# A change to a kernel

A Trainium2 kernel in Tile. Each change is traced through the code before it is run; then its result is given, and at the end why.

## The inputs

The reference program's inputs, by name, type and shape:

~~~text
L0_attn_x: float32 [4, 1024, 256]
L0_attn_W_xproj: float32 [130, 256]
L0_attn_dt_bias: float32 [2]
L0_attn_A_log: float32 [2]
L0_attn_D: float32 [2]
L0_ffn_w1: float32 [256, 1024]
L0_ffn_b1: float32 [1024]
L0_ffn_w2: float32 [1024, 256]
L0_ffn_b2: float32 [256]
L1_attn_Wqkv: float32 [256, 768]
L1_attn_bqkv: float32 [768]
L1_attn_Wout: float32 [256, 256]
L1_attn_bout: float32 [256]
L1_attn_omega: float32 [2, 16, 16, 32]
L1_attn_quad_nodes: float32 [2]
L1_attn_quad_weights: float32 [2]
L1_ffn_router_w: float32 [8, 256]
L1_ffn_expert_bias: float32 [8]
L1_ffn_w1: float32 [8, 512, 256]
L1_ffn_w3: float32 [8, 512, 256]
L1_ffn_w2: float32 [8, 256, 512]
L1_ffn_sw1: float32 [2, 512, 256]
L1_ffn_sw3: float32 [2, 512, 256]
L1_ffn_sw2: float32 [2, 256, 512]
~~~

## The kernel

This version passes the check below. Parts that the changes do not touch are left out, as marked.

~~~python
from contextlib import ExitStack
from types import SimpleNamespace
import numpy as np
import concourse.bass as bass
import concourse.tile as tile
from concourse import mybir
from concourse._compat import with_exitstack
from concourse.masks import make_identity, make_lower_triangular, make_upper_triangular
F32 = mybir.dt.float32
I32 = mybir.dt.int32
AF = mybir.ActivationFunctionType
ALU = mybir.AluOpType
AX = mybir.AxisListType
NO_SYNC = mybir.DependencyInfo(mybir.DependencyClass.NoSync, mybir.DependencyReason.DATA)
P = 128
NB, T, D = 4, 1024, 256
TB = 512
NT = TB // P
NBLK = NB * T // TB
KC = D // P
NST, NH1 = 64, 2
HID0 = 1024
NH, HD, NF = 16, 16, 64
VW = 32
NE, NSH, HID = 8, 2, 512
NTOK = NB * T
NSLOT = (2 * NTOK + NE * (P - 1)) // P
LN_EPS = 1e-5
CLIP_LO = float(np.exp(-20.0))
_VEC = {}
# ... lines 31 to 36 left out
NVEC = _at
NVEC0 = _VEC["bqkv"].start
def _later(name):
    return slice(_VEC[name].start - NVEC0, _VEC[name].stop - NVEC0)
NCOL = HID0 // P + 2
PSUM_BANKS = (2, 2, 4)
@with_exitstack
def two_layers(ctx: ExitStack, tc: tile.TileContext, x, vecs, cols, wx, w1, w2, wqkv, wout, om, rw, moe, out):
    nc = tc.nc
    const = ctx.enter_context(tc.tile_pool(name="const", bufs=1))
    dram = ctx.enter_context(tc.tile_pool(name="dram", bufs=1, space=bass.MemoryType.DRAM))
    xp = ctx.enter_context(tc.tile_pool(name="xp", bufs=1))
    sm = ctx.enter_context(tc.tile_pool(name="sm", bufs=2))
    psum = [
        ctx.enter_context(tc.tile_pool(name=f"psum{n}", bufs=bufs, space=bass.MemoryType.PSUM))
        for n, bufs in enumerate(PSUM_BANKS)
    ]
    def bank(name, n):
        return psum[n].tile([P, 512], F32, tag="bank", name=name)
    xv = x.rearrange("b (n c p) d -> (b n) p c d", c=NT, p=P)
    xs = [xp.tile([P, NT, D], F32, tag=f"x{i}", name=f"x{i}") for i in range(NBLK)]
    l0_pool = tc.tile_pool(name="l0", bufs=1, side="right")
    wk0 = l0_pool.__enter__()
    wx_sb = wk0.tile([P, KC, 2 + 2 * NST], F32, name="wx_sb")
    vec0 = wk0.tile([P, NVEC0], F32, name="vec0")
    w1_sb = wk0.tile([P, KC, HID0], F32, name="w1_sb")
    w2_sb = wk0.tile([P, HID0 // P, D], F32, name="w2_sb")
    att_pool = tc.tile_pool(name="att", bufs=1)
    wka = att_pool.__enter__()
    wqkv_sb = wka.tile([P, KC, 3 * D], F32, name="wqkv_sb")
    wout_sb = wka.tile([P, KC, D], F32, name="wout_sb")
    om_sb = wka.tile([P, 2, P], F32, name="om_sb")
    vec = const.tile([P, NVEC - NVEC0], F32, name="vec")
    col = const.tile([P, NCOL], F32, name="col")
    rw_sb = const.tile([P, KC, NE], F32, name="rw_sb")
# ... lines 72 to 81 left out
    nc.sync.dma_start(out=wout_sb, in_=wout)
    nc.sync.dma_start(out=rw_sb, in_=rw)
    for i in range(2, NBLK):
        nc.sync.dma_start(out=xs[i], in_=xv[i])
    ident = const.tile([P, P], F32, name="ident")
    make_identity(nc, ident)
    mask_le = const.tile([P, P], F32, name="mask_le")
    make_upper_triangular(nc, mask_le)
    mask_gt = const.tile([P, P], F32, name="mask_gt")
    make_lower_triangular(nc, mask_gt, diag=False)
    ones = const.tile([P, P], F32, name="ones")
    nc.gpsimd.memset(ones, 1.0)
    mask_lt = const.tile([P, P], F32, name="mask_lt")
    make_upper_triangular(nc, mask_lt, diag=False)
    rev = const.tile([P, NE], F32, name="rev")
    for e in range(NE):
        nc.gpsimd.memset(rev[:, e : e + 1], float(NE - e))
    xg = dram.tile([NSLOT * P, D], F32, name="xg")
    yg = dram.tile([NSLOT * P, D], F32, name="yg")
    hot = const.tile([P, 2, NTOK // P, NE], F32, name="hot")
    wgt = const.tile([P, 2, NTOK // P], F32, name="wgt")
    ahead = const.tile([P, NTOK // P + 1, NE], F32, name="ahead")
    nc.gpsimd.memset(ahead[:, 0, :], 0.0)
    slot = const.tile([P, 2, NTOK // P], mybir.dt.int32, name="slot")
    whose = const.tile([1, NSLOT], mybir.dt.int32, name="whose")
    neg_a = const.tile([P, NH1], F32, name="neg_a")
    nc.scalar.activation(neg_a, vec0[:, _VEC["A_log"]], AF.Exp)
    nc.vector.tensor_scalar_mul(neg_a, neg_a, -1.0)
    d_plus = const.tile([P, NH1], F32, name="d_plus")
    nc.vector.tensor_scalar_add(d_plus, vec0[:, _VEC["D"]], 1.0)
    def rsqrt(v, shape, tag):
        r = sm.tile(shape, F32, tag=f"{tag}_r", name=f"{tag}_r")
        s = sm.tile(shape, F32, tag=f"{tag}_s", name=f"{tag}_s")
        nc.vector.tensor_single_scalar(s.bitcast(I32), v.bitcast(I32), 1, ALU.logical_shift_right)
        nc.vector.tensor_scalar(r.bitcast(I32), s.bitcast(I32), -1.0, float(0x5F3759DF), ALU.mult, ALU.add)
        for _ in range(3):
            nc.vector.scalar_tensor_tensor(s, r, -0.5, r, ALU.mult, ALU.mult)
            nc.vector.tensor_mul(s, s, v)
            nc.vector.scalar_tensor_tensor(r, s, 1.5, r, ALU.add, ALU.mult)
        return r
    def transposed(t, i, tiles, n, engines):
        width = len(tiles) * P
        engines = list(engines)
        for c0 in range(0, KC, 512 // width):
            chunks = range(c0, min(KC, c0 + 512 // width))
            ps = bank(f"ps_t{t.name}_{c0}", n)
            at = 0
            for c in chunks:
                for j in tiles:
                    nc.tensor.transpose(ps[:, at : at + P], xs[i][:, j, c * P : (c + 1) * P], ident)
                    at += P
            engines.pop(0)(t[:, c0 : chunks[-1] + 1, :].rearrange("p c t -> p (c t)"), ps[:, :at])
        return t
    def layernorm(i):
        st = sm.tile([P, NT, 6], F32, tag="ln_st", name=f"ln_st{i}")
        mv = sm.tile([P, NT, 2], F32, tag="ln_mv", name=f"ln_mv{i}")
        v = sm.tile([P, NT], F32, tag="ln_v", name=f"ln_v{i}")
        for j in range(NT):
            nc.vector.bn_stats(st[:, j, :], xs[i][:, j, :])
            nc.vector.bn_aggr(mv[:, j, :], st[:, j, :])
        nc.vector.tensor_scalar_add(v, mv[:, :, 1], LN_EPS)
        r = rsqrt(v, [P, NT], "ln")
        for j in range(NT):
            nc.vector.tensor_scalar(
                xs[i][:, j, :], xs[i][:, j, :], mv[:, j, 0:1], r[:, j : j + 1], ALU.subtract, ALU.mult
            )
    tasks = []
    class Task:
        def __init__(self, run, cost, rank, after=(), pool=None, banks=0, hold=1.5):
            self.run, self.cost, self.rank, self.after = run, cost, rank, [d for d in after if d[0] is not None]
            self.pool, self.banks, self.hold, self.end = pool, banks, hold, None
            tasks.append(self)
# ... lines 154 to 174 left out
    states = [None] * NB
    ssd_end, ffn_end, proj_end, tail_end = {}, {}, {}, {}
    def ssd_block(i, wk):
        x_i = xs[i]
        v = SimpleNamespace(am={}, bs={}, wt={}, y={})
        def small(tag):
            return sm.tile([P, NT, NH1], F32, tag=f"ssd_{tag}", name=f"ssd_{tag}{i}")
        def turn_x():
            v.xt = wk.tile([P, KC, TB], F32, tag="xt", name=f"xt{i}")
            transposed(v.xt, i, range(NT), 0, (nc.vector.tensor_copy, nc.scalar.copy))
            v.bcT = wk.tile([NST, 2, TB], F32, tag="bcT", name=f"bcT{i}", bufs=2)
        def project(s):
            ps = bank(f"ps_bc{i}_{s}", 0)
            for k in range(KC):
                nc.tensor.matmul(
                    ps[:NST, :],
                    wx_sb[:, k, NH1 + s * NST : NH1 + (s + 1) * NST],
                    v.xt[:, k, :],
                    start=(k == 0),
                    stop=(k == KC - 1),
                )
            nc.scalar.copy(v.bcT[:, s, :], ps[:NST, :])
        def steps():
            ps = bank(f"ps_dtb{i}", 0).rearrange("p (j n) -> p j n", j=NT)
# ... lines 199 to 207 left out
            dtb = v.dtb = wk.tile([P, NT, NH1 + NST], F32, tag="dtb", name=f"dtb{i}", bufs=2)
            nc.scalar.copy(dtb, ps[:, :, : NH1 + NST])
            z, e, w, w2, q, dt, a = v.chain = [small(t) for t in ("z", "e", "w", "w2", "q", "dt", "a")]
            bias = vec0[:, _VEC["dt_bias"]].unsqueeze(1).to_broadcast([P, NT, NH1])
# ... lines 212 to 219 left out
            for n in (15.0, 13.0, 11.0, 9.0, 7.0, 5.0, 3.0):
                nc.vector.scalar_tensor_tensor(q, q, 1.0 / n, w2, ALU.add, ALU.mult)
            nc.vector.scalar_tensor_tensor(q, q, 1.0, w, ALU.add, ALU.mult)
            nc.vector.tensor_scalar_max(z, z, 0.0)
            nc.vector.scalar_tensor_tensor(dt, q, 2.0, z, ALU.mult, ALU.add)
            nc.vector.tensor_mul(a, dt, neg_a.unsqueeze(1).to_broadcast([P, NT, NH1]))
        def sums():
            dt, a = v.chain[5:]
            ps = bank(f"ps_cum{i}", 0)
            af = a.rearrange("p j h -> p (j h)")
            n8 = NT * NH1
            for s, m in enumerate((mask_le, mask_gt, ones)):
                nc.tensor.matmul(ps[:, s * n8 : (s + 1) * n8], m, af, start=True, stop=True)
            ex = v.ex = sm.tile([P, 3, NT, NH1], F32, tag="ssd_ex", name=f"ssd_ex{i}")
            nc.scalar.activation(ex.rearrange("p s j h -> p (s j h)"), ps[:, : 3 * n8], AF.Exp)
            dts = v.dts = small("dts")
            nc.vector.tensor_mul(dts, dt, ex[:, 1])
            shade(0)
        def shade(j):
            v.am[j] = wk.tile([P, NH1, P], F32, tag="am", name=f"am{i}_{j}", bufs=2)
            v.bs[j] = wk.tile([P, NH1, NST], F32, tag="bs", name=f"bs{i}_{j}", bufs=2)
            for h in range(NH1):
                nc.gpsimd.tensor_scalar_mul(v.am[j][:, h, :], mask_gt, v.chain[6][:, j, h : h + 1])
            for h in range(NH1):
                nc.gpsimd.tensor_scalar_mul(v.bs[j][:, h, :], v.dtb[:, j, NH1:], v.dts[:, j, h : h + 1])
        def weights(j):
            tok = slice(j * P, (j + 1) * P)
# ... lines 247 to 250 left out
            sc = wk.tile([P, P], F32, tag="sc", name=f"sc{i}_{j}", bufs=2)
            dec = wk.tile([P, NH1, P], F32, tag="dec", name=f"dec{i}_{j}", bufs=2)
            nc.scalar.activation(dec.rearrange("p h l -> p (h l)"), ps[:, P : (1 + NH1) * P], AF.Exp)
            nc.vector.tensor_mul(sc, ps[:, :P], mask_le)
            v.wt[j] = wk.tile([P, NH1, P], F32, tag="wt", name=f"wt{i}_{j}", bufs=2)
# ... lines 256 to 261 left out
        def outputs(j):
            state = states[i // 2]
            tok = slice(j * P, (j + 1) * P)
            first = i % 2 == 0 and j == 0
            ps_y = bank(f"ps_y{i}_{j}", 0)
            for h in range(NH1):
                nc.tensor.matmul(
                    ps_y[:, h * P : (h + 1) * P],
                    v.wt[j][:, h, :],
                    x_i[:, j, h * P : (h + 1) * P],
                    start=True,
                    stop=True,
                )
            if not first:
                nc.tensor.matmul(
                    ps_y[:, D : 2 * D], v.bcT[:, 1, tok], state.rearrange("n h p -> n (h p)"), start=True, stop=True
                )
            v.y[j] = ps_y
        def advance(j):
            state = states[i // 2]
            first, last = i % 2 == 0 and j == 0, i % 2 == 1 and j == NT - 1
            if not last:
# ... lines 284 to 292 left out
                new = wk.tile([NST, NH1, P], F32, tag="state", name=f"state{i}_{j}", bufs=2)
                if first:
                    nc.vector.tensor_copy(new.rearrange("n h p -> n (h p)"), ps_s[:NST, :D])
                else:
                    for h in range(NH1):
                        nc.vector.scalar_tensor_tensor(
# ... lines 299 to 302 left out
                            ALU.mult,
                            ALU.add,
                        )
                states[i // 2] = new
            ps_y = v.y[j]
            for h in range(NH1):
                xh = x_i[:, j, h * P : (h + 1) * P]
                nc.vector.scalar_tensor_tensor(
                    xh, xh, d_plus[:, h : h + 1], ps_y[:, h * P : (h + 1) * P], ALU.mult, ALU.add
                )
                if not first:
                    nc.vector.scalar_tensor_tensor(
                        xh, ps_y[:, D + h * P : D + (h + 1) * P], v.ex[:, 0, j, h : h + 1], xh, ALU.mult, ALU.add
                    )
            if j == NT - 1:
                layernorm(i)
        r = i
        t_x = Task(turn_x, 0.9, r, [(ssd_end.get(i - 1), 0.0)], 0, 2)
        t_b = Task(lambda: project(0), 1.8, r + 0.1, [(t_x, 1.7)], 0, 1)
        t_c = Task(lambda: project(1), 1.8, r + 0.2, [(t_x, 1.7)], 0, 1)
        t_d = Task(steps, 1.8, r + 0.05, [(t_x, 1.7)], 0, 1)
        t_u = Task(sums, 0.7, r + 0.3, [(t_d, 6.5)], 0, 1, 1.0)
        t_s = None
        for j in range(NT):
            s = r + 0.3 + 0.15 * j
            t_w = Task(lambda j=j: weights(j), 0.7, s, [(t_c, 1.5), (t_b, 1.5), (t_u, 4.0), (t_s, 0.0)], 0, 1, 2.0)
            t_y = Task(lambda j=j: outputs(j), 0.9, s + 0.1, [(t_w, 2.8), (t_s, 1.5), (ssd_end.get(i - 1), 1.5)], 0, 1, 2.5)
            t_s = Task(lambda j=j: advance(j), 0.5, s + 0.1, [(t_y, 0.0)], 0, 1, 1.5)
        ssd_end[i] = t_s
    def ffn_block(i, wk):
        v = SimpleNamespace(ps=None)
        def turn_x():
            v.xT = wk.tile([P, KC, TB], F32, tag="xT", name=f"xT{i}")
            transposed(v.xT, i, range(NT), 1, (nc.vector.tensor_copy, nc.scalar.copy))
            v.hT = wk.tile([P, HID0 // P, TB], F32, tag="hT", name=f"hT{i}")
        def hidden(ms):
            for m in ms:
                ps = bank(f"ps_h{i}_{m}", 1)
                for k in range(KC):
                    nc.tensor.matmul(
                        ps, w1_sb[:, k, m * P : (m + 1) * P], v.xT[:, k, :], start=(k == 0), stop=(k == KC - 1)
                    )
                nc.scalar.activation(v.hT[:, m, :], ps, AF.Gelu, bias=col[:, m : m + 1])
        def outputs(j):
            if j == 0:
                b2 = vec0[:, _VEC["b2"]].unsqueeze(1).to_broadcast([P, NT, D])
                nc.gpsimd.tensor_add(xs[i], xs[i], b2)
            if j % 2 == 0:
                v.ps = bank(f"ps_f{i}_{j}", 1).rearrange("p (s d) -> p s d", s=2)
            for m in range(HID0 // P):
                nc.tensor.matmul(
                    v.ps[:, j % 2, :],
                    v.hT[:, m, j * P : (j + 1) * P],
                    w2_sb[:, m, :],
                    start=(m == 0),
                    stop=(m == HID0 // P - 1),
                )
            if j % 2 == 1:
                nc.vector.tensor_add(xs[i][:, j - 1 : j + 1, :], v.ps, xs[i][:, j - 1 : j + 1, :])
            if j == NT - 1:
                layernorm(i)
        r = i + 1.4
        last = Task(turn_x, 0.9, r, [(ssd_end[i], 10.0), (ffn_end.get(i - 1), 0.0)], 1, 2)
        wait = 1.7
        for n in range(2):
            last = Task(lambda n=n: hidden(range(4 * n, 4 * n + 4)), 7.0, r + 0.25 * n, [(last, wait)], 1, 2, 1.0)
            wait = 0.0
        wait = 1.2
        for j in range(NT):
            last = Task(lambda j=j: outputs(j), 3.5, r + 0.5 + 0.12 * j, [(last, wait)], 1, (j + 1) % 2, 1.5)
            wait = 0.0
        ffn_end[i] = last
    front, used_end, feat_end, at_tile = {}, {}, {}, {}
    TH = TB // 2
    NJ = NT // 2
    def attn_front(hb, wk):
        i, j0 = hb // 2, hb % 2 * NJ
        v = SimpleNamespace()
        bq = vec[:, _later("bqkv")]
        def turn_x():
            v.xT = wk.tile([P, KC, TH], F32, tag="xTa", name=f"xTa{hb}", bufs=2)
            transposed(v.xT, i, range(j0, j0 + NJ), 2, (nc.scalar.copy,))
            v.qk = wk.tile([P, NJ, 2 * D], F32, tag="qk", name=f"qk{hb}", bufs=2)
            v.sq = wk.tile([P, NJ, 2 * D], F32, tag="qkT", name=f"sq{hb}", bufs=1)
            v.v1 = wk.tile([P, NJ, NH, VW], F32, tag="v1", name=f"v1{hb}", bufs=2)
            nc.gpsimd.memset(v.v1[:, :, :, HD:], 0.0)
            nc.gpsimd.memset(v.v1[:, :, :, HD : HD + 1], 1.0)
        def project(j):
            ps = bank(f"ps_qk{hb}_{j}", 2)
            for k in range(KC):
                nc.tensor.matmul(
                    ps, v.xT[:, k, j * P : (j + 1) * P], wqkv_sb[:, k, : 2 * D], start=(k == 0), stop=(k == KC - 1)
                )
            nc.vector.tensor_add(v.qk[:, j, :], ps, bq[:, : 2 * D])
            nc.gpsimd.tensor_mul(v.sq[:, j, :], v.qk[:, j, :], v.qk[:, j, :])
            if j < NJ - 1:
                return
            ss = sm.tile([P, NJ * 2 * NH], F32, tag="ss", name=f"ss{hb}")
            nc.vector.tensor_reduce(ss, v.sq.rearrange("p j (h e) -> p (j h) e", e=HD), AX.X, ALU.add)
            nc.vector.tensor_scalar_max(ss, ss, 1e-24)
            rn = rsqrt(ss, [P, NJ * 2 * NH], "qkn").rearrange("p (j h) -> p j h", j=NJ)
            for j in range(NJ):
                qkh = v.qk[:, j, :].rearrange("p (h e) -> p h e", e=HD)
                nc.gpsimd.tensor_mul(qkh, qkh, rn[:, j, :].unsqueeze(2).to_broadcast([P, 2 * NH, HD]))
        def values():
            ps = bank(f"ps_v{hb}", 2).rearrange("p (j d) -> p j d", j=NJ)
            for j in range(NJ):
                for k in range(KC):
                    nc.tensor.matmul(
                        ps[:, j, :],
                        v.xT[:, k, j * P : (j + 1) * P],
                        wqkv_sb[:, k, 2 * D :],
                        start=(k == 0),
                        stop=(k == KC - 1),
                    )
            for j in range(NJ):
                nc.vector.tensor_add(
                    v.v1[:, j, :, :HD],
                    ps[:, j, :].rearrange("p (h e) -> p h e", e=HD),
                    bq[:, 2 * D :].rearrange("p (h e) -> p h e", e=HD),
                )
        def turn_qk(s):
            if s == 1:
                v.qkT = wk.tile([P, 4, TH], F32, tag="qkT", name=f"qkT{hb}", bufs=1)
            ps = bank(f"ps_qkT{hb}_{s}", 2)
            for q in range(2):
                for j in range(NJ):
                    at = (q * NJ + j) * P
                    c = 2 * s + q
                    nc.tensor.transpose(ps[:, at : at + P], v.qk[:, j, c * P : (c + 1) * P], ident)
            nc.scalar.copy(v.qkT[:, 2 * s : 2 * s + 2, :].rearrange("p c t -> p (c t)"), ps)
        def features(s):
            ft = wk.tile([P, 4, 2, TH], F32, tag="qkf", name=f"{'qk'[s]}f{hb}", bufs=4)
            front.setdefault(hb, {})[s] = ft
            front[hb]["v"] = v.v1
            ps = [bank(f"ps_p{hb}_{s}{r}", 2) for r in range(4)]
            for q in range(2):
                for r in range(4):
                    rows = slice(r * 2 * HD, (r + 1) * 2 * HD)
                    nc.tensor.matmul(
                        ps[r][:, q * TH : (q + 1) * TH],
                        om_sb[rows, q, :],
                        v.qkT[rows, 2 * s + q, :],
                        start=True,
                        stop=True,
                    )
            for r in range(4):
                f = ft[:, r].rearrange("p q t -> p (q t)")
                if r % 2 == 0:
                    nc.vector.tensor_scalar(f, ps[r], fcap, ffloor, ALU.min, ALU.max)
                    nc.scalar.activation(f, f, AF.Exp, bias=fbias)
                    if s == 0:
                        nc.gpsimd.tensor_scalar_mul(f, f, csq)
                else:
                    nc.scalar.activation(f, ps[r], AF.Relu, bias=fcap, scale=-1.0)
                    nc.scalar.activation(f, f, AF.Exp, bias=twenty, scale=-1.0)
                    if s == 0:
                        nc.gpsimd.tensor_scalar(f, f, CLIP_LO, csq, ALU.max, ALU.mult)
                    else:
                        nc.vector.tensor_scalar_max(f, f, CLIP_LO)
        r = hb / 2 + 2.0
        used = used_end.get(hb - 2)
        t_x = Task(turn_x, 0.45, r, [(ffn_end[i], 10.0), (used, 0.0), (constants, 0.0)], 2, 1)
        t_q = Task(lambda: project(0), 1.8, r, [(t_x, 1.3)], 2, 1)
        t_q = Task(lambda: project(1), 1.8, r, [(t_q, 0.0), (feat_end.get(hb - 1), 0.0)], 2, 1)
        t_v = Task(values, 1.8, r + 0.1, [(t_x, 1.3)], 2, 1)
        t_k = Task(lambda: turn_qk(1), 0.45, r + 0.2, [(t_q, 9.0)], 2, 1)
        t_q = Task(lambda: turn_qk(0), 0.45, r + 0.2, [(t_k, 0.0)], 2, 1)
        t_k = Task(lambda: features(1), 0.95, r + 0.3, [(t_k, 1.5), (used, 0.0)], 2, 4, 2.5)
        feat_end[hb] = Task(lambda: features(0), 0.95, r + 0.3, [(t_q, 1.5), (t_k, 0.0), (t_v, 0.0)], 2, 4, 2.5)
    def attn_back(hb, wk):
        i, j0 = hb // 2, hb % 2 * NJ
        sc, kt, o, oT = {}, {}, {}, {}
        def scores(j):
            qf, kf = front[hb][0], front[hb][1]
            if j == 0:
                bout = vec[:, _later("bout")].unsqueeze(1).to_broadcast([P, NJ, D])
                nc.gpsimd.tensor_add(xs[i][:, j0 : j0 + NJ, :], xs[i][:, j0 : j0 + NJ, :], bout)
            tok = slice(j * P, (j + 1) * P)
            sc[j] = []
            for q in range(2):
                ps = [bank(f"ps_sc{hb}_{j}_{q}{s}", 2) for s in range(2)]
                for r in range(4):
                    for s in range(2):
                        rows = slice(s * NF, (s + 1) * NF)
                        nc.tensor.matmul(
                            ps[s][:, r * P : (r + 1) * P], kf[rows, r, q, tok], qf[rows, r, q, tok], start=True, stop=True
                        )
                t = wk.tile([P, 8, P], F32, tag="sc", name=f"sc{hb}_{j}_{q}", bufs=2)
                mask = mask_le.unsqueeze(1).to_broadcast([P, 4, P])
                for s in range(2):
                    t_s = t[:, 4 * s : 4 * s + 4, :]
                    ps_s = ps[s].rearrange("p (r t) -> p r t", t=P)
                    if (q, s) == (0, 0):
                        nc.scalar.copy(t_s, ps_s)
                        nc.gpsimd.tensor_mul(t_s, t_s, mask)
                    else:
                        nc.vector.tensor_mul(t_s, ps_s, mask)
                sc[j].append(t)
        def turn_keys(j):
            kf = front[hb][1]
            tok = slice(j * P, (j + 1) * P)
            kt[j] = wk.tile([P, 2, 4 * P], F32, tag="kt", name=f"kt{hb}_{j}", bufs=1)
            for q in range(2):
                ps = bank(f"ps_k{hb}_{j}_{q}", 2)
                for r in range(4):
                    nc.tensor.transpose(ps[:, r * P : (r + 1) * P], kf[:, r, q, tok], ident)
                nc.scalar.copy(kt[j][:, q, :], ps)
        def outputs(j):
            qf, v1 = front[hb][0], front[hb]["v"]
            tok = slice(j * P, (j + 1) * P)
            first = hb % 4 == 0 and j == 0
            ps_o = bank(f"ps_o{hb}_{j}", 2)
            for g in range(4):
                for own in ((True,) if first else (False, True)):
                    for c in range(4):
                        h = 4 * g + c
                        f, s = h // 2, h % 2
                        nc.tensor.matmul(
                            ps_o[c * VW : (c + 1) * VW, g * P : (g + 1) * P],
                            v1[:, j, h, :] if own else kv[:, h, :],
                            sc[j][f // 4][:, 4 * s + f % 4, :] if own else qf[:, f % 4, f // 4, tok],
                            start=first or not own,
                            stop=own,
                        )
            o[j] = wk.tile([P, 4 * P], F32, tag="oraw", name=f"oraw{hb}_{j}", bufs=2)
            nc.scalar.copy(o[j], ps_o)
        def advance(j):
            v1 = front[hb]["v"]
            ps_v = bank(f"ps_s{hb}_{j}", 2)
            for q in range(2):
                for s in range(2):
                    for r in range(4):
                        nc.tensor.matmul(
                            ps_v[r * VW : (r + 1) * VW, (2 * q + s) * NF : (2 * q + s + 1) * NF],
                            v1[:, j, 8 * q + 2 * r + s, :],
                            kt[j][:, q, r * P + s * NF : r * P + (s + 1) * NF],
                            start=True,
# ... lines 541 to 546 left out
        def turn_state(j):
            ps_kv = bank(f"ps_kv{hb}_{j}", 2)
            for q in range(2):
                nc.tensor.transpose(ps_kv[:, q * P : (q + 1) * P], state[:, q * 2 * NF : (q + 1) * 2 * NF], ident)
            for s in range(2):
                rows = slice(s * NF, (s + 1) * NF)
                nc.scalar.copy(
                    kv[rows].rearrange("p (f s) e -> p f s e", s=2)[:, :, s, :],
                    ps_kv[rows, : 2 * P].rearrange("p (f e) -> p f e", e=VW),
                )
        def turn(j):
            ps = bank(f"ps_to{hb}_{j}", 2)
            for g in range(4):
                nc.tensor.transpose(ps[:, g * P : (g + 1) * P], o[j][:, g * P : (g + 1) * P], ident)
            oh = ps.rearrange("p (h e) -> p h e", e=VW)
            den = sm.tile([P, NH], F32, tag="den", name=f"den{hb}_{j}")
            nc.vector.tensor_scalar_max(den.unsqueeze(2), oh[:, :, HD : HD + 1], 1e-6)
            nc.vector.reciprocal(den, den)
            o[j] = wk.tile([P, D], F32, tag="o", name=f"o{hb}_{j}", bufs=2)
            nc.vector.tensor_mul(
                o[j].rearrange("p (h e) -> p h e", e=HD), oh[:, :, :HD], den.unsqueeze(2).to_broadcast([P, NH, HD])
            )
        def turn_back(j):
            ps = bank(f"ps_oT{hb}_{j}", 2)
            for c in range(KC):
                nc.tensor.transpose(ps[:, c * P : (c + 1) * P], o[j][:, c * P : (c + 1) * P], ident)
            oT[j] = wk.tile([P, KC, P], F32, tag="oT", name=f"oT{hb}_{j}", bufs=2)
            nc.scalar.copy(oT[j].rearrange("p c t -> p (c t)"), ps[:, :D])
        def project(j):
            ps = bank(f"ps_w{hb}_{j}", 2)
            for c in range(KC):
                nc.tensor.matmul(ps[:, :D], oT[j][:, c, :], wout_sb[:, c, :], start=(c == 0), stop=(c == KC - 1))
            x_j = xs[i][:, j0 + j, :]
            nc.vector.tensor_add(x_j, ps[:, :D], x_j)
            if hb % 2 == 1 and j == NJ - 1:
                layernorm(i)
        for j in range(NJ):
            n = NJ * hb + j
            r = hb / 2 + 2.4 + 0.25 * j
            before = at_tile.get(n - 1, {})
            far = at_tile.get(n - 2, {})
            last = hb % 4 == 3 and j == NJ - 1
            t_c = Task(lambda j=j: scores(j), 1.8, r, [(feat_end[hb], 7.0), (before.get("o"), 0.0)], 2, 4, 2.0)
            t_k = Task(lambda j=j: turn_keys(j), 0.9, r + 0.01, [(feat_end[hb], 3.0), (before.get("s"), 0.0)], 2, 2)
            t_o = Task(
                lambda j=j: outputs(j), 2.0, r + 0.02, [(t_c, 3.5), (before.get("kv"), 1.5), (far.get("to"), 0.0)], 2, 1, 1.2
            )
            at_tile[n] = dict(o=t_o)
            if not last:
                t_s = at_tile[n]["s"] = Task(lambda j=j: advance(j), 0.5, r + 0.03, [(t_k, 1.8), (before.get("kv"), 0.0)], 2, 1)
                at_tile[n]["kv"] = Task(lambda j=j: turn_state(j), 0.25, r - 0.1, [(t_s, 1.5), (t_o, 0.0)], 2, 1)
            t_t = at_tile[n]["to"] = Task(lambda j=j: turn(j), 0.45, r + 0.04, [(t_o, 1.3), (far.get("oT"), 0.0)], 2, 1, 1.8)
            t_t = at_tile[n]["oT"] = Task(lambda j=j: turn_back(j), 0.25, r, [(t_t, 2.2), (far.get("w"), 0.0)], 2, 1)
            t_w = at_tile[n]["w"] = Task(lambda j=j: project(j), 0.9, r, [(t_t, 1.3)], 2, 1)
        used_end[hb], proj_end[hb] = t_o, t_w
    def attn_tail(i, wk):
        v = SimpleNamespace()
        def turn_x():
            v.xT = wk.tile([P, KC, TB], F32, tag="xTr", name=f"xTr{i}")
            transposed(v.xT, i, range(NT), 2, (nc.scalar.copy, nc.scalar.copy))
        r = i + 3.6
        t_x = Task(turn_x, 0.9, r, [(proj_end[2 * i + 1], 10.0), (tail_end.get(i - 1), 0.0)], 2, 2)
        tail_end[i] = Task(lambda: router(i, v.xT), 1.8, r, [(t_x, 2.0)], 2, 1)
    def router(i, xT):
        shape = [P, NT, NE]
        at = slice(i * NT, (i + 1) * NT)
        def small(tag, width=NE):
            return sm.tile([P, NT, width], F32, tag=f"rt_{tag}", name=f"rt_{tag}{i}")
        ps = bank(f"ps_r{i}", 2)[:, : NT * NE].rearrange("p (j e) -> p j e", e=NE)
        for j in range(NT):
            for k in range(KC):
                nc.tensor.matmul(
                    ps[:, j, :], xT[:, k, j * P : (j + 1) * P], rw_sb[:, k, :], start=(k == 0), stop=(k == KC - 1)
                )
        lg = small("lg")
        nc.vector.tensor_add(lg, ps, vec[:, _later("rb")].unsqueeze(1).to_broadcast(shape))
        revb = rev.unsqueeze(1).to_broadcast(shape)
        tops = []
        for n in range(2):
            m, eq, pos = small(f"m{n}", 1), small(f"eq{n}"), small(f"pos{n}", 1)
            nc.vector.tensor_reduce(m, lg, AX.X, ALU.max)
            nc.vector.tensor_tensor(eq, lg, m.to_broadcast(shape), ALU.is_equal)
            nc.vector.tensor_mul(eq, eq, revb)
            nc.vector.tensor_reduce(pos, eq, AX.X, ALU.max)
            nc.vector.tensor_tensor(hot[:, n, at, :], eq, pos.to_broadcast(shape), ALU.is_equal)
            if n == 0:
                nc.vector.scalar_tensor_tensor(lg, hot[:, 0, at, :], -3.0e38, lg, ALU.mult, ALU.add)
            tops.append(m)
        e, r = small("e", 1), small("r", 1)
        nc.vector.tensor_sub(e, tops[1], tops[0])
        nc.scalar.activation(e, e, AF.Exp)
        nc.vector.tensor_scalar_add(r, e, 1.0)
        nc.vector.reciprocal(wgt[:, 0, at].unsqueeze(2), r)
        nc.vector.tensor_mul(wgt[:, 1, at].unsqueeze(2), e, wgt[:, 0, at].unsqueeze(2))
        sel = small("sel")
        nc.vector.tensor_add(sel, hot[:, 0, at, :], hot[:, 1, at, :])
        for j in range(NT):
            t = i * NT + j
            nc.vector.tensor_add(ahead[:, t + 1, :], ahead[:, t, :], sel[:, j, :])
    def dispatch(wk):
        step128 = wk.tile([P, NTOK // P], F32, name="step128")
        nc.gpsimd.iota(
            step128, [[P, NTOK // P]], base=0, channel_multiplier=0, allow_small_or_imprecise_dtypes=True
        )
        tile_no = wk.tile([1, NSLOT], F32, name="tile_no")
        nc.gpsimd.iota(tile_no, [[1, NSLOT]], base=0, channel_multiplier=0, allow_small_or_imprecise_dtypes=True)
        shape = [P, NTOK // P, NE]
        sel = wk.tile(shape, F32, name="sel")
# ... lines 655 to 658 left out
        ps = bank("ps_n", 2)[:, :NE]
        nc.tensor.matmul(ps, ones, ahead[:, NTOK // P, :], start=True, stop=True)
        n_e = sm.tile([P, NE], F32, name="n_e")
        nc.vector.tensor_copy(n_e, ps)
        full = wk.tile([P, NE, NTOK // P], F32, name="full")
# ... lines 664 to 667 left out
        run = [sm.tile([P, 2 * NE], F32, name=f"run{n}") for n in range(2)]
        for r in run:
            nc.vector.memset(r, 0.0)
        nc.vector.tensor_reduce(run[0][:, NE + 1 :], full[:, : NE - 1, :], AX.X, ALU.add)
        for s, n in enumerate((1, 2, 4)):
            a, b = run[s % 2], run[(s + 1) % 2]
            nc.vector.tensor_add(b[:, NE:], a[:, NE:], a[:, NE - n : 2 * NE - n])
        first = run[1][:, NE:]
        after = wk.tile([1, NSLOT, NE - 1], F32, name="after")
        nc.vector.tensor_tensor(
            after,
            tile_no.unsqueeze(2).to_broadcast([1, NSLOT, NE - 1]),
            first[:1, 1:].unsqueeze(1).to_broadcast([1, NSLOT, NE - 1]),
            ALU.is_ge,
        )
        own = wk.tile([1, NSLOT], F32, name="own")
        nc.vector.tensor_reduce(own, after, AX.X, ALU.add)
        nc.vector.tensor_copy(whose, own)
        base = sm.tile([P, NE], F32, name="base")
        nc.vector.tensor_scalar_mul(base, first, float(P))
        at = wk.tile(shape, F32, name="at")
        nc.vector.tensor_add(at, place.rearrange("p (t e) -> p t e", e=NE), base.unsqueeze(1).to_broadcast(shape))
        for n in range(2):
            mine = wk.tile(shape, F32, tag="mine", name=f"mine{n}", bufs=2)
            nc.vector.tensor_mul(mine, hot[:, n], at)
            sf = wk.tile([P, NTOK // P], F32, tag="sf", name=f"sf{n}", bufs=2)
            nc.vector.tensor_reduce(sf, mine, AX.X, ALU.add)
            nc.vector.tensor_copy(slot[:, n, :], sf)
        for i in range(NBLK):
            for j in range(NT):
                for n in range(2):
                    t = i * NT + j
                    ins = nc.gpsimd.indirect_dma_start(
                        out=xg,
                        out_offset=bass.IndirectOffsetOnAxis(ap=slot[:, n, t : t + 1], axis=0),
# ... lines 703 to 707 left out
    def shared_jobs(blocks, wk, w, n_bank, into=None):
        def hidden(i, n, xT):
            gT = wk.tile([P, HID // P, TB], F32, tag="gT", name=f"gT{n}_{i}", bufs=2)
            for m in range(HID // P):
                ps = [bank(f"ps_g{n}_{i}_{m}_{s}", n_bank[s]) for s in range(2)]
                for s in range(2):
                    for k in range(KC):
                        nc.tensor.matmul(
                            ps[s],
                            w[n][:, 2 * s + k, m * P : (m + 1) * P],
                            xT[:, k, :],
                            start=(k == 0),
                            stop=(k == KC - 1),
                        )
                sl = wk.tile([P, TB], F32, tag="sl", name=f"sl{n}_{i}_{m}", bufs=2)
# ... lines 723 to 748 left out
        for i in blocks:
            xT = wk.tile([P, KC, TB], F32, tag="xTs", name=f"xTs{i}")
            transposed(xT, i, range(NT), n_bank[0], (nc.scalar.copy, nc.vector.tensor_copy))
            yield 1.0
            for n in range(NSH):
                gT = yield from hidden(i, n, xT)
                if due:
                    yield from output(*due)
                due = i, n, gT
        yield from output(*due)
    def slot_tiles(w13, w2, wk):
        xeT, ge, geT, of = {}, {}, {}, {}
        def turn(s):
            xe = wk.tile([P, D], F32, tag="xe", name=f"xe{s}", bufs=4)
            nc.sync.dma_start(out=xe, in_=xg[s * P : (s + 1) * P, :])
            ps = bank(f"ps_xe{s}", 0)
            for c in range(KC):
                nc.tensor.transpose(ps[:, c * P : (c + 1) * P], xe[:, c * P : (c + 1) * P], ident)
            xeT[s] = wk.tile([P, KC, P], F32, tag="xeT", name=f"xeT{s}", bufs=2)
            nc.scalar.copy(xeT[s].rearrange("p c t -> p (c t)"), ps[:, :D])
        def hidden(s):
            e = of[s] = nc.tensor.value_load(whose[:1, s : s + 1], min_val=0, max_val=NE - 1)
# ... lines 771 to 780 left out
            se = wk.tile([P, HID], F32, tag="se", name=f"se{s}", bufs=2)
            nc.scalar.activation(se, pg[0], AF.Silu)
            ge[s] = wk.tile([P, HID], F32, tag="ge", name=f"ge{s}", bufs=2)
            nc.vector.tensor_mul(ge[s], se, pg[1])
        def turn_hidden(s):
            ps = bank(f"ps_gT{s}", 1)
            for m in range(HID // P):
                nc.tensor.transpose(ps[:, m * P : (m + 1) * P], ge[s][:, m * P : (m + 1) * P], ident)
            geT[s] = wk.tile([P, HID // P, P], F32, tag="geT", name=f"geT{s}", bufs=2)
            nc.vector.tensor_copy(geT[s].rearrange("p m t -> p (m t)"), ps)
        def output(s):
# ... lines 792 to 800 left out
            ye = wk.tile([P, D], F32, tag="ye", name=f"ye{s}", bufs=2)
            nc.scalar.copy(ye, ps[:, :D])
            nc.sync.dma_start(out=yg[s * P : (s + 1) * P, :], in_=ye)
        turn(0)
        for s in range(NSLOT):
            hidden(s)
            if s > 0:
                output(s - 1)
            if s < NSLOT - 1:
                turn(s + 1)
            turn_hidden(s)
        output(NSLOT - 1)
    def combine_block(i, wk):
        for j in range(NT):
            t = i * NT + j
            for n in range(2):
                y = wk.tile([P, D], F32, tag="y", name=f"y{t}_{n}", bufs=8)
                nc.gpsimd.indirect_dma_start(
                    out=y,
                    out_offset=None,
# ... lines 821 to 823 left out
                x_j = xs[i][:, j, :]
                nc.vector.scalar_tensor_tensor(x_j, y, wgt[:, n, t : t + 1], x_j, ALU.mult, ALU.add)
        layernorm(i)
        nc.sync.dma_start(out=out.rearrange("b (n c p) d -> (b n) p c d", c=NT, p=P)[i], in_=xs[i])
    node, weight = col[:, NCOL - 2 : NCOL - 1], col[:, NCOL - 1 : NCOL]
    fcap = const.tile([P, 1], F32, name="fcap")
    ffloor = const.tile([P, 1], F32, name="ffloor")
    fbias = const.tile([P, 1], F32, name="fbias")
    csq = const.tile([P, 1], F32, name="csq")
    twenty = const.tile([P, 1], F32, name="twenty")
    nc.gpsimd.memset(twenty, 20.0)
    kv = wka.tile([P, NH, VW], F32, name="kv")
    nc.gpsimd.memset(kv, 0.0)
    state = wka.tile([P, 4 * NF], F32, name="state")
    def attn_constants():
        v, s, r = (sm.tile([P, P], F32, tag=f"nd_{t}", name=f"nd_{t}", bufs=1) for t in "vsr")
        nc.vector.tensor_scalar(v, vec[:, _later("node")], 0.0, 2.0, ALU.max, ALU.mult)
        nc.scalar.activation(s, v, AF.Sqrt)
        nc.vector.tensor_scalar_max(r, s, 1e-30)
        nc.vector.reciprocal(r, r)
        nc.vector.tensor_mul(r, r, v)
        nc.vector.tensor_add(s, s, r)
        nc.vector.tensor_scalar_mul(s, s, 0.5)
        nc.vector.tensor_mul(om_sb, om_sb, s.unsqueeze(1).to_broadcast([P, 2, P]))
        nc.vector.tensor_scalar_add(fcap, node, 20.0)
        nc.vector.tensor_scalar_add(ffloor, node, -20.0)
        nc.vector.tensor_scalar_mul(fbias, node, -1.0)
        nc.vector.tensor_scalar(csq, weight, 0.0, 1.0 / 32.0, ALU.max, ALU.mult)
    def fill_slots(wk):
        zero = wk.tile([P, 1024], F32, name="zero")
        nc.gpsimd.memset(zero, 0.0)
        rows = xg.rearrange("(p n) d -> p (n d)", p=P)
        for c in range(0, NSLOT * D, 1024):
            n = min(1024, NSLOT * D - c)
            tc.keep_in_program_order(nc.scalar.dma_start(out=rows[:, c : c + n], in_=zero[:, :n]))
    early, sent = [0], [1, 2, 3]
    with tc.manual_schedule(engines={mybir.EngineType.PE}):
        for i in range(NBLK):
            ssd_block(i, wk0)
            ffn_block(i, wk0)
        constants = Task(attn_constants, 0.0, 1.0, [(ssd_end[0], 0.0)])
        Task(lambda: fill_slots(wk0), 0.0, 2.0, [(ffn_end[0], 0.0)])
        for hb in range(2 * NBLK):
            attn_front(hb, wka)
            attn_back(hb, wka)
            if hb % 2 == 1:
                attn_tail(hb // 2, wka)
        second = SimpleNamespace()
        def open_second():
            l0_pool.__exit__(None, None, None)
            second.ww = tc.tile_pool(name="l1w", bufs=1, side="right")
            ww = second.ww.__enter__()
            second.w = [ww.tile([P, 6, HID], F32, tag="w", name=f"w{n}", bufs=NSH) for n in range(NSH)]
            for n in range(NSH):
                nc.sync.dma_start(out=second.w[n], in_=moe[n])
            second.own = tc.tile_pool(name="l1o", bufs=1, side="right")
            own = second.own.__enter__()
            second.own_x = {i: own.tile([P, NT, D], F32, tag=f"own{i}", name=f"own{i}") for i in early}
            second.ws = tc.tile_pool(name="l1s", bufs=1, side="right")
            ws = second.wk = second.ws.__enter__()
            second.jobs = shared_jobs(early, ws, second.w, (0, 1), second.own_x)
        last = Task(open_second, 0.0, 0.0, [(ffn_end[NBLK - 1], 0.0)])
        wait = 20.0
        for k in range(1 + len(early) * NSH * 6):
            last = Task(lambda: next(second.jobs), 3.5, 100.0, [(last, wait)])
            wait = 0.0
        trace_tasks()
        for _ in second.jobs:
# ... lines 892 to 894 left out
        wr_pool = tc.tile_pool(name="l1r", bufs=1)
        wr = wr_pool.__enter__()
        w13 = wr.tile([P, NE * 4 * HID], F32, name="w13")
        w2e = wr.tile([P, NE * 2 * HID], F32, name="w2e")
# ... lines 899 to 909 left out
        for i in early:
            nc.gpsimd.tensor_add(xs[i], xs[i], own_x[i])
        for _ in shared_jobs(sent, ws, w, (0, 1)):
            pass
        second.ws.__exit__(None, None, None)
        second.own.__exit__(None, None, None)
        with tc.tile_pool(name="l1e", bufs=1, side="right") as ws:
            slot_tiles(w13, w2e, ws)
        with tc.tile_pool(name="l1c", bufs=1, side="right") as ws:
# ... lines 919 to 924 left out
def _rows(w):
    w = np.asarray(w)
    return w.reshape(-1, P, w.shape[-1]).transpose(1, 0, 2)
def _layout(g):
    omega = g["L1_attn_omega"]
    om = np.zeros((P, 2, P), omega.dtype)
    for h in range(NH):
        r0, c0 = (h % 8) * HD, (h % 2) * NF
        om[r0 : r0 + HD, h // 8, c0 : c0 + NF] = omega[:, h].transpose(1, 0, 2).reshape(HD, NF)
    nodes, weights = (np.tile(np.repeat(g[f"L1_attn_quad_{k}"], 32), 2)[:, None] for k in ("nodes", "weights"))
    def expert(w1, w3, w2):
        return np.concatenate([_rows(w1.T), _rows(w3.T), _rows(w2.T).reshape(P, 2, HID)], axis=1)
# ... lines 937 to 958 left out
def kernel(**inputs):
# ... lines 960 to 963 left out
    args = [
        nc.dram_tensor(f"in_{k}", a.shape, mybir.dt.from_np(a.dtype), kind="ExternalInput").ap()
        for k, a in arrays.items()
    ]
    out = nc.dram_tensor("out", (NB, T, D), F32, kind="ExternalOutput").ap()
# ... lines 969 to 973 left out
~~~

## The check

Each version is built for the chip and then run in the instruction-level simulator with its race detector on. The run must end, and the outputs must be finite and agree with the reference within bounds. A version can fail by a data race, a semaphore race, a deadlock, NaN or inf, wrong values, a read of memory that it has not written, or a refusal by the build. The simulator fills memory that was never written with NaN and refuses most reads of bytes that still belong to an earlier tile. Tile gives a tile its slot at its first write; tiles of one tag take their slots in the order in which the code first writes them, while other ready work may be reordered; a deadlock over slots is found when the kernel is built.

## Change 1, to the kernel above

~~~diff
--- before.py
+++ after.py
@@ -372,7 +372,7 @@
             last = Task(lambda j=j: outputs(j), 3.5, r + 0.5 + 0.12 * j, [(last, wait)], 1, (j + 1) % 2, 1.5)
             wait = 0.0
         ffn_end[i] = last
-    front, used_end, feat_end, at_tile = {}, {}, {}, {}
+    front, used_end, feat_end, qk_end, at_tile = {}, {}, {}, {}, {}
     TH = TB // 2
     NJ = NT // 2
     def attn_front(hb, wk):
@@ -380,13 +380,10 @@
         v = SimpleNamespace()
         bq = vec[:, _later("bqkv")]
         def turn_x():
-            v.xT = wk.tile([P, KC, TH], F32, tag="xTa", name=f"xTa{hb}", bufs=2)
+            v.xT = wk.tile([P, KC, TH], F32, tag="xTa", name=f"xTa{hb}", bufs=3)
             transposed(v.xT, i, range(j0, j0 + NJ), 2, (nc.scalar.copy,))
             v.qk = wk.tile([P, NJ, 2 * D], F32, tag="qk", name=f"qk{hb}", bufs=2)
-            v.sq = wk.tile([P, NJ, 2 * D], F32, tag="qkT", name=f"sq{hb}", bufs=1)
-            v.v1 = wk.tile([P, NJ, NH, VW], F32, tag="v1", name=f"v1{hb}", bufs=2)
-            nc.gpsimd.memset(v.v1[:, :, :, HD:], 0.0)
-            nc.gpsimd.memset(v.v1[:, :, :, HD : HD + 1], 1.0)
+            v.ss = sm.tile([P, NJ, 2 * NH], F32, tag="ss", name=f"ss{hb}")
         def project(j):
             ps = bank(f"ps_qk{hb}_{j}", 2)
             for k in range(KC):
@@ -394,17 +391,22 @@
                     ps, v.xT[:, k, j * P : (j + 1) * P], wqkv_sb[:, k, : 2 * D], start=(k == 0), stop=(k == KC - 1)
                 )
             nc.vector.tensor_add(v.qk[:, j, :], ps, bq[:, : 2 * D])
-            nc.gpsimd.tensor_mul(v.sq[:, j, :], v.qk[:, j, :], v.qk[:, j, :])
+            sq = wk.tile([P, 2 * D], F32, tag="sq", name=f"sq{hb}_{j}", bufs=2)
+            nc.gpsimd.tensor_mul(sq, v.qk[:, j, :], v.qk[:, j, :])
+            nc.vector.tensor_reduce(v.ss[:, j, :], sq.rearrange("p (h e) -> p h e", e=HD), AX.X, ALU.add)
             if j < NJ - 1:
                 return
-            ss = sm.tile([P, NJ * 2 * NH], F32, tag="ss", name=f"ss{hb}")
-            nc.vector.tensor_reduce(ss, v.sq.rearrange("p j (h e) -> p (j h) e", e=HD), AX.X, ALU.add)
+            ss = v.ss.rearrange("p j h -> p (j h)")
             nc.vector.tensor_scalar_max(ss, ss, 1e-24)
             rn = rsqrt(ss, [P, NJ * 2 * NH], "qkn").rearrange("p (j h) -> p j h", j=NJ)
             for j in range(NJ):
                 qkh = v.qk[:, j, :].rearrange("p (h e) -> p h e", e=HD)
                 nc.gpsimd.tensor_mul(qkh, qkh, rn[:, j, :].unsqueeze(2).to_broadcast([P, 2 * NH, HD]))
         def values():
+            v.v1 = wk.tile([P, NJ, NH, VW], F32, tag="v1", name=f"v1{hb}", bufs=2)
+            nc.gpsimd.memset(v.v1[:, :, :, HD:], 0.0)
+            nc.gpsimd.memset(v.v1[:, :, :, HD : HD + 1], 1.0)
+            front.setdefault(hb, {})["v"] = v.v1
             ps = bank(f"ps_v{hb}", 2).rearrange("p (j d) -> p j d", j=NJ)
             for j in range(NJ):
                 for k in range(KC):
@@ -434,7 +436,6 @@
         def features(s):
             ft = wk.tile([P, 4, 2, TH], F32, tag="qkf", name=f"{'qk'[s]}f{hb}", bufs=4)
             front.setdefault(hb, {})[s] = ft
-            front[hb]["v"] = v.v1
             ps = [bank(f"ps_p{hb}_{s}{r}", 2) for r in range(4)]
             for q in range(2):
                 for r in range(4):
@@ -460,14 +461,14 @@
                         nc.gpsimd.tensor_scalar(f, f, CLIP_LO, csq, ALU.max, ALU.mult)
                     else:
                         nc.vector.tensor_scalar_max(f, f, CLIP_LO)
-        r = hb / 2 + 2.0
+        r = hb / 2 + 1.3
         used = used_end.get(hb - 2)
-        t_x = Task(turn_x, 0.45, r, [(ffn_end[i], 10.0), (used, 0.0), (constants, 0.0)], 2, 1)
+        t_x = Task(turn_x, 0.45, r, [(qk_end.get(hb - 2), 0.0), (ffn_end[i], 10.0), (constants, 0.0)], 2, 1)
         t_q = Task(lambda: project(0), 1.8, r, [(t_x, 1.3)], 2, 1)
-        t_q = Task(lambda: project(1), 1.8, r, [(t_q, 0.0), (feat_end.get(hb - 1), 0.0)], 2, 1)
-        t_v = Task(values, 1.8, r + 0.1, [(t_x, 1.3)], 2, 1)
-        t_k = Task(lambda: turn_qk(1), 0.45, r + 0.2, [(t_q, 9.0)], 2, 1)
-        t_q = Task(lambda: turn_qk(0), 0.45, r + 0.2, [(t_k, 0.0)], 2, 1)
+        t_q = Task(lambda: project(1), 1.8, r, [(t_q, 0.0)], 2, 1)
+        t_v = Task(values, 1.8, r + 0.1, [(t_x, 1.3), (used, 0.0)], 2, 1)
+        t_k = Task(lambda: turn_qk(1), 0.45, r + 0.2, [(t_q, 9.0), (feat_end.get(hb - 1), 0.0)], 2, 1)
+        t_q = qk_end[hb] = Task(lambda: turn_qk(0), 0.45, r + 0.2, [(t_k, 0.0)], 2, 1)
         t_k = Task(lambda: features(1), 0.95, r + 0.3, [(t_k, 1.5), (used, 0.0)], 2, 4, 2.5)
         feat_end[hb] = Task(lambda: features(0), 0.95, r + 0.3, [(t_q, 1.5), (t_k, 0.0), (t_v, 0.0)], 2, 4, 2.5)
     def attn_back(hb, wk):
@@ -582,7 +583,7 @@
                 layernorm(i)
         for j in range(NJ):
             n = NJ * hb + j
-            r = hb / 2 + 2.4 + 0.25 * j
+            r = hb / 2 + 1.7 + 0.25 * j
             before = at_tile.get(n - 1, {})
             far = at_tile.get(n - 2, {})
             last = hb % 4 == 3 and j == NJ - 1
@@ -602,9 +603,10 @@
     def attn_tail(i, wk):
         v = SimpleNamespace()
         def turn_x():
-            v.xT = wk.tile([P, KC, TB], F32, tag="xTr", name=f"xTr{i}")
-            transposed(v.xT, i, range(NT), 2, (nc.scalar.copy, nc.scalar.copy))
-        r = i + 3.6
+            v.xT = [wk.tile([P, KC, TH], F32, tag="xTa", name=f"xTr{i}_{n}", bufs=3) for n in range(2)]
+            for n in range(2):
+                transposed(v.xT[n], i, range(n * NJ, (n + 1) * NJ), 2, (nc.scalar.copy,))
+        r = i + 2.9
         t_x = Task(turn_x, 0.9, r, [(proj_end[2 * i + 1], 10.0), (tail_end.get(i - 1), 0.0)], 2, 2)
         tail_end[i] = Task(lambda: router(i, v.xT), 1.8, r, [(t_x, 2.0)], 2, 1)
     def router(i, xT):
@@ -616,7 +618,11 @@
         for j in range(NT):
             for k in range(KC):
                 nc.tensor.matmul(
-                    ps[:, j, :], xT[:, k, j * P : (j + 1) * P], rw_sb[:, k, :], start=(k == 0), stop=(k == KC - 1)
+                    ps[:, j, :],
+                    xT[j // NJ][:, k, j % NJ * P : (j % NJ + 1) * P],
+                    rw_sb[:, k, :],
+                    start=(k == 0),
+                    stop=(k == KC - 1),
                 )
         lg = small("lg")
         nc.vector.tensor_add(lg, ps, vec[:, _later("rb")].unsqueeze(1).to_broadcast(shape))
@@ -850,11 +856,11 @@
         nc.vector.tensor_scalar_mul(fbias, node, -1.0)
         nc.vector.tensor_scalar(csq, weight, 0.0, 1.0 / 32.0, ALU.max, ALU.mult)
     def fill_slots(wk):
-        zero = wk.tile([P, 1024], F32, name="zero")
+        zero = wk.tile([P, 512], F32, name="zero")
         nc.gpsimd.memset(zero, 0.0)
         rows = xg.rearrange("(p n) d -> p (n d)", p=P)
-        for c in range(0, NSLOT * D, 1024):
-            n = min(1024, NSLOT * D - c)
+        for c in range(0, NSLOT * D, 512):
+            n = min(512, NSLOT * D - c)
             tc.keep_in_program_order(nc.scalar.dma_start(out=rows[:, c : c + n], in_=zero[:, :n]))
     early, sent = [0], [1, 2, 3]
     with tc.manual_schedule(engines={mybir.EngineType.PE}):
~~~

### Trace

1. The hunks in order.
   - `qk_end` is added as a dict.
   - `turn_x`: tag `xTa` gets 3 slots, `sq` and `v1` leave, and `v.ss` of shape [128, 2, 32] arrives.
   - `project`: a per-j `sq` under its own tag with 2 slots, and a per-j reduce into `v.ss[:, j, :]`.
   - `values`: allocates `v1`, fills its pad and registers `front[hb]["v"]`; `features` loses that line.
   - The Task edges and ranks of `attn_front` change (rank falls by 0.7), as do the ranks of `attn_back` and the tail.
   - Tail: two half tiles under tag `xTa`. `router` indexes them by `j // NJ`.
   - `fill_slots`: chunk of 512.

2. Indices and shapes. NJ = 2 and TH = 256. In `router`, j = 0 reads tile 0 columns 0:128, j = 1 tile 0 columns 128:256, j = 2 tile 1 columns 0:128, and j = 3 tile 1 columns 128:256. The tail fills tile n from `range(n * NJ, (n + 1) * NJ)`, so token order agrees. In `transposed`, width is 256 and `512 // width` is 2, so one bank holds both chunks and one copy engine is popped; the one-element tuple suffices. The task still declares two banks and uses two.

3. `fill_slots`. NSLOT = 9208 // 128 = 71, and 71 * 256 = 18176. The first trip covers 0:512, a middle one 9216:9728, and the last starts at 17920 with n = 256. The chunks cover all of `xg`, so no unwritten row is left.

4. The norm path. For j = 0, `sq` [128, 512] is written on GpSimd from `v.qk[:, 0, :]`, which the VectorE add has written; the reduce folds 32 groups of 16 into `v.ss[:, 0, :]`. For j = 1 the other 32 columns are filled, then `ss = v.ss.rearrange(...)` sees 64 written columns. The scaling by `rn` overwrites `v.qk` only after both squares were read; Tile tracks that write-after-read. All operands lie in SBUF, so GpSimd meets no PSUM. The value given to `v.bitcast(I32)` in `rsqrt` is now a rearranged view instead of a tile; the view is contiguous, but whether the view type offers that method is not visible. It remains a small doubt.

5. Is `qk` overwritten or stuck? `qk(hb)` takes the slot of hb-2, whose last reader on TensorE is `turn_qk(0)`. `t_x` lists `qk_end.get(hb - 2)`, so that reader is earlier in the TensorE order. For hb = 0 and 1 the None entry is filtered by `d[0] is not None`.

6. `qkT`, one slot. `turn_qk(1)` of hb writes it after `feat_end.get(hb - 1)`, and both `features` of hb-1 precede that. The move from `project(1)` is consistent, since `project(1)` no longer touches the tag. `ss` has two slots and its readers are VectorE work only; hb+2 cannot start until `qk_end[hb]`.

7. `v1`, two slots. `values(hb)` waits for `used_end[hb-2]`, the last `outputs`. But `advance` also reads `v1`; could it come later in TensorE order? Then the memset and add wait, and `ps_v` holds one of 4 banks. The last `advance` of hb-2 needs `before["kv"]` with 0.0 delay and `t_k` with 1.8; `outputs` needs the same `kv` with 1.5 plus the scores. Ranks are hb/2 + 0.98 against hb/2 + 1.4 for `values`, so `advance` is favoured. One held bank alone would not stop the tasks that take one or two banks either. `front[hb]["v"]` is set in `values`; its reader follows `feat_end[hb]`, which lists `t_v`.

8. `xTa`, three slots, fronts only. `turn_x(hb)` reuses hb-3. Its readers are both `project` calls and `values`. `qk_end[hb-2]` follows `feat_end[hb-3]`, which follows `t_v` of hb-3 and, through `t_q`, both projects. That closes without the tail.

9. With the tail two extra tiles enter the ring. Consider the order 2i+4, xTr_0, xTr_1, 2i+5. Then, if `router(i)` has not yet read the tail's tiles, 2i+5 takes the slot of 2i+4, whose `values` waits for `used_end[2i+2]`, while `turn_x(2i+5)` waits for `qk_end[2i+3]`, hence `feat_end[2i+2]`. No printed edge forces `values(2i+4)` first. In that order TensorE, kept in order, could stand at `project(0)` of 2i+5, which reads the transpose copy that has no slot yet, before reaching the reader: a deadlock. So can tail i fall there?

10. Tail i starts 10 units after `proj_end[2i+1]` at rank i + 2.9. `turn_x(2i+4)` needs `ffn_end[i+2]` plus 10; the ranks of that ffn begin at i + 3.4 and its PE cost is about 29. For i = 0, block 0's attention ranks end near 2.45, below the 3.4 of ffn block 2, so the tail normally precedes front 4: 0, 1, T, T, 2, 3 or 0, 1, 2, 3, T, T, 4. In the latter, 4 takes the slot of 3, whose `values` has rank 2.9 and has `used_end[1]` satisfied before the tail. For i = 1 the partner is front 6, gated by ffn block 3 at 4.4 and up, against tail rank 3.9. For i = 2 there is no front 8. The dangerous order needs an ffn two blocks ahead to finish early.

11. Other tail placements: 4, 5, T, T, 6. The first T tile takes the slot of 3, the second the slot of 4, whose `values` needs only `used_end[2]`, long past. Front 6 takes 5, whose `values` needs `used_end[3]`, earlier than tail 1. The next front after T must meet `router`, ready 2.0 after the tail's transposes at rank i + 2.9, ahead of front ranks. `trace_tasks` is left out, so the exact pick order cannot be replayed.

12. Space. `xTa` adds 2 KiB, the separate `sq` 4 KiB, `xTr` leaves with 4 KiB, and `zero` gives back 2 KiB in the other pool. The sum while both pools are open is unchanged; afterwards `att` is 2 KiB larger beside the layer-1 pools, and the total cannot be formed. The Trainium skill's SBUF page gives about 208 KiB usable per partition.

13. PSUM. The banks used per task match the declared counts (tail 2, values 1, project 1). Tile orders two engines' accesses to the same bank within a tile, so the collision between engines that the skill's PSUM page warns of does not arise from the moved lines.

14. Weighing: values and reads agree on every printed line. The riskiest new access is the tail's write of `xTr{i}_{n}` into the `xTa` ring; its slots are closed for likely orders by `(ffn_end[i], 10.0)` in front of later fronts and by the lower rank of earlier `values`, though not by a strict edge. A deadlock is the leading alternative, with the view's bitcast and space behind it. The forecast is that the version passes.

Verdict before the run: it passes the check (chance of passing: 72 in 100).

### Result

The version passed the check. It also gave the right result on a Trainium2 chip.

## Why change 1 passed

A near version deadlocked:

~~~text
DeadlockException: Deadlock detected!
Tile v13_1635 (needed by I-1636, InstMemset from kernel.py::388) is waiting for a slot of tag 'v1' of pool 'att' (bufs=3); all of that tag's slots are held by v10_737, v11_749, v12_1623.
Tile qkT0_887 (needed by I-893, InstTensorCopy from kernel.py::433) is waiting for a slot of tag 'qkT' of pool 'att' (bufs=1); all of that tag's slots are held by sq1_748.
Tile am2_2_1299 (needed by I-1301, InstTensorScalarPtr from kernel.py::242) is waiting for a slot of tag 'am' of pool 'l0' (bufs=2); all of that tag's slots are held by am2_0_978, am2_1_1039.
[cut]
~~~

From that version to this one (the hunks that bear on the fault; 3 others are left out):

~~~diff
--- before.py
+++ after.py
@@ -384,8 +384,5 @@
             transposed(v.xT, i, range(j0, j0 + NJ), 2, (nc.scalar.copy,))
             v.qk = wk.tile([P, NJ, 2 * D], F32, tag="qk", name=f"qk{hb}", bufs=2)
-            v.sq = wk.tile([P, NJ, 2 * D], F32, tag="qkT", name=f"sq{hb}", bufs=1)
-            v.v1 = wk.tile([P, NJ, NH, VW], F32, tag="v1", name=f"v1{hb}", bufs=3)
-            nc.gpsimd.memset(v.v1[:, :, :, HD:], 0.0)
-            nc.gpsimd.memset(v.v1[:, :, :, HD : HD + 1], 1.0)
+            v.ss = sm.tile([P, NJ, 2 * NH], F32, tag="ss", name=f"ss{hb}")
         def project(j):
             ps = bank(f"ps_qk{hb}_{j}", 2)
@@ -395,9 +392,10 @@
                 )
             nc.vector.tensor_add(v.qk[:, j, :], ps, bq[:, : 2 * D])
-            nc.gpsimd.tensor_mul(v.sq[:, j, :], v.qk[:, j, :], v.qk[:, j, :])
+            sq = wk.tile([P, 2 * D], F32, tag="sq", name=f"sq{hb}_{j}", bufs=2)
+            nc.gpsimd.tensor_mul(sq, v.qk[:, j, :], v.qk[:, j, :])
+            nc.vector.tensor_reduce(v.ss[:, j, :], sq.rearrange("p (h e) -> p h e", e=HD), AX.X, ALU.add)
             if j < NJ - 1:
                 return
-            ss = sm.tile([P, NJ * 2 * NH], F32, tag="ss", name=f"ss{hb}")
-            nc.vector.tensor_reduce(ss, v.sq.rearrange("p j (h e) -> p (j h) e", e=HD), AX.X, ALU.add)
+            ss = v.ss.rearrange("p j h -> p (j h)")
             nc.vector.tensor_scalar_max(ss, ss, 1e-24)
             rn = rsqrt(ss, [P, NJ * 2 * NH], "qkn").rearrange("p (j h) -> p j h", j=NJ)
@@ -463,10 +464,10 @@
         r = hb / 2 + 1.3
         used = used_end.get(hb - 2)
-        t_x = Task(turn_x, 0.45, r, [(ffn_end[i], 10.0), (used_end.get(hb - 3), 0.0), (constants, 0.0)], 2, 1)
+        t_x = Task(turn_x, 0.45, r, [(qk_end.get(hb - 2), 0.0), (ffn_end[i], 10.0), (constants, 0.0)], 2, 1)
         t_q = Task(lambda: project(0), 1.8, r, [(t_x, 1.3)], 2, 1)
-        t_q = Task(lambda: project(1), 1.8, r, [(t_q, 0.0), (feat_end.get(hb - 1), 0.0)], 2, 1)
-        t_v = Task(values, 1.8, r + 0.1, [(t_x, 1.3)], 2, 1)
-        t_k = Task(lambda: turn_qk(1), 0.45, r + 0.2, [(t_q, 9.0)], 2, 1)
-        t_q = Task(lambda: turn_qk(0), 0.45, r + 0.2, [(t_k, 0.0)], 2, 1)
+        t_q = Task(lambda: project(1), 1.8, r, [(t_q, 0.0)], 2, 1)
+        t_v = Task(values, 1.8, r + 0.1, [(t_x, 1.3), (used, 0.0)], 2, 1)
+        t_k = Task(lambda: turn_qk(1), 0.45, r + 0.2, [(t_q, 9.0), (feat_end.get(hb - 1), 0.0)], 2, 1)
+        t_q = qk_end[hb] = Task(lambda: turn_qk(0), 0.45, r + 0.2, [(t_k, 0.0)], 2, 1)
         t_k = Task(lambda: features(1), 0.95, r + 0.3, [(t_k, 1.5), (used, 0.0)], 2, 4, 2.5)
         feat_end[hb] = Task(lambda: features(0), 0.95, r + 0.3, [(t_q, 1.5), (t_k, 0.0), (t_v, 0.0)], 2, 4, 2.5)
~~~

The place where it could most easily break is the one-slot tag `qkT`. In the near version `v.sq` shared that tag. The message shows `sq1_748` holding the slot while `qkT0_887` waits for it.

`project(0)` of half-block 1 first writes `sq1`. The slot is freed only after the `tensor_reduce` in `project(1)` of half-block 1. That task carried the edge `(feat_end.get(hb - 1), 0.0)`, so on the in-order TensorE it came after `features(0)` of half-block 0, which reads `qkT0`. That is the cycle. The waits for `v13` and `am2_2` are likely downstream of it.

In this version `sq` has its own tag with `bufs=2`, and each tile is reduced in the `project` call that fills it. The `feat_end` edge now stands on `turn_qk(1)`, the task whose copy first writes `qkT`. So `qkT1` comes after every reader of `qkT0`.

The deciding rule comes from the message and the check: a tile takes its slot at first write, in code order. The kernel before the change had the same shared tag and edge. No printed edge protected it, only its later ranks and the picks of `trace_tasks`, which is left out. The near version gave no program. The pass on the chip was observed separately.

The trace in hindsight. The forecast was right. Step 6 decided it: it moves the `feat_end` wait to the writer of `qkT` and notes that `project(1)` has left the tag, which is what the near version lacked. It did not describe the old cycle.

Two claims are false. Step 10 says "For i = 2 there is no front 8", but `NBLK` is 4 * 1024 // 512 = 8, so `range(2 * NBLK)` gives fronts 0 to 15; front 8 exists, and tails 2 to 5 have the partners 8, 10, 12 and 14, which the step left unexamined. Step 11 says "The next front after T must meet `router`", but in its own order 4, 5, T, T, 6, front 6 takes the slot of 5. Front 7 is the first to take a T slot.

The other numbers recount correctly: 71 slots, the last chunk at 17920, ranks 0.98 and 1.4, PE cost 28.9.

The result settles the bitcast of the view, the space, and the `xTa` order for the schedule built. Steps 10 and 11 rested on ranks, with `trace_tasks` left out.

To carry over. When work of a later block is moved ahead in a hand-ordered TensorE queue, check for each one-slot tag that two kinds of tile share whether the later block's tile can be first written before the earlier block's, while its release waits behind the earlier block's readers.
